# A change to a kernel

A Trainium2 kernel in raw Bass. Each change is traced through the code before it is run; then its result is given, and at the end why.

## The inputs

From the reference program:

~~~python
kernel_name = 'mk_xattn_ffn_d2_seqx_r8_77e9d5'
~~~

The reference program's inputs, by name, type and shape:

~~~text
x: float32 [4, 256, 256]
itok_BxS_13_99985: int32 [4, 256]
ctx_2048: float32 [4, 256, 256]
L0_ffn_weight: bfloat16 [256, 256]
L1_xattn_Wq: float32 [256, 256]
L1_xattn_bq: float32 [256]
L1_xattn_Wkv: float32 [256, 512]
L1_xattn_bkv: float32 [512]
L1_xattn_Wp: float32 [256, 256]
L1_xattn_bp: float32 [256]
L1_ffn_weight: float32 [256, 256]
L1_ffn_bias: float32 [256]
~~~

## The kernel

This version passes the check below. Parts that the changes do not touch are left out, as marked.

~~~python
from contextlib import ExitStack
import concourse.bass as bass
from concourse import mybir
P = 128
F32 = mybir.dt.float32
BF16 = mybir.dt.bfloat16
I16 = mybir.dt.int16
I32 = mybir.dt.int32
F16 = mybir.dt.float16
ALU = mybir.AluOpType
ACT = mybir.ActivationFunctionType
AX = mybir.AxisListType
EPS = 1e-5
ROUND = 1.5 * 2.0 ** 23
E4M3_MAX = 448.0
E4M3_MIN_NORMAL = 2.0 ** -6
E4M3_ROUND = 1.5 * 2.0 ** 20
LN255 = 5.541263545158426
VOCAB = 12500
FIRST_MAINS = 5
EARLY_NORMS = 3
ROOT_GROUPS = ((0, 1), (1, 3), (3, 5), (5, 7), (7, 8))
QT_BY_DVE = (5, 7)
KEY_PARTS = (7, 10)
KV_FIRST = 5
PARTS = 3
PAIRS = 4
WEIGH_LAG = 6
HALF_UNIT = 2.0 ** 24
DIVIDE_AT = 8
def build(nc, x, tok, ctx_in, w8, wq, bq, wkv, bkv, wp, bp, wt, bt, scratch, out):
    T = x.shape[0] * x.shape[1]
    D = x.shape[2]
    NT = T // P
    NK = ctx_in.shape[0] * ctx_in.shape[1]
    KT = NK // P
    E = ctx_in.shape[0]
    C = D // P
    H = 16
    HD = D // H
    NP = H // 2
    PER = VOCAB // E
    SCALE = 1.0 / HD ** 0.5
# ... lines 44 to 48 left out
    with ExitStack() as st:
        def sb(name, shape, dt=F32):
            return st.enter_context(nc.sbuf_tensor(name, shape, dt))
        def sem(name):
            return st.enter_context(nc.semaphore(name))
# ... lines 54 to 86 left out
        ctxT = sb("ctxT", [P, C, NK])
        wkv_s = sb("wkv_s", [P, C, 2 * D])
# ... lines 89 to 92 left out
        bkv_b = sb("bkv_b", [P, 2 * D])
# ... lines 94 to 102 left out
        kv = sb("kv", [P, KT, 2 * D])
        kmax = sb("kmax", [P, KT, H])
        kscale = sb("kscale", [P, KT, H])
        kinv = sb("kinv", [P, KT, H])
        kq = sb("kq", [P, KT, H, HD])
        krest = sb("krest", [P, KT, H, HD])
        ksplit = sb("ksplit", [P, KT * H, 4, HD], BF16)
# ... lines 110 to 147 left out
        G = 2
        NG = NT // G
# ... lines 150 to 167 left out
        linv = sb("linv", [P, H])
        att = krest[:, :, :, :].rearrange("p t h d -> p t (h d)")
        attT = sb("attT", [P, 2, 2 * C, P])
        x4 = vq
        ps = st.enter_context(nc.psum_tensor("ps", [P, 8, 512], F32))
        TRB = [4, 5]
        KVB = [6, 7]
        NS = 3
        PV_BANKS = [6, 7, 6]
        ld_ctx = [sem("ld_ctx0"), sem("ld_ctx1")]
        ld_tok, ld_wkv, ld_bkv = sem("ld_tok"), sem("ld_wkv"), sem("ld_bkv")
        ld_w8, ld_wt, ld_wq, ld_wp, ld_b = sem("ld_w8"), sem("ld_wt"), sem("ld_wq"), sem("ld_wp"), sem("ld_b")
        gathered = [sem(f"gathered{t}") for t in range(NT)]
        stored = sem("stored")
        consts, idents = sem("consts"), sem("idents")
# ... lines 183 to 186 left out
        sched_ready, extra_ready = sem("sched_ready"), sem("extra_ready")
        ctxT_full, ctxT_ready = sem("ctxT_full"), sem("ctxT_ready")
        kv_full, kv_ready = sem("kv_full"), sem("kv_ready")
        wide_full, wide_used = sem("wide_full"), sem("wide_used")
        w_ready = sem("w_ready")
        sums1_ready, rstd_ready, h_ready, h_late = sem("sums1_ready"), sem("rstd_ready"), sem("h_ready"), sem("h_late")
        sums2_ready, rstd2, h2_ready = sem("sums2_ready"), sem("rstd2"), sem("h2_ready")
        sums3_ready, rstd3, h3_ready = sem("sums3_ready"), sem("rstd3"), sem("h3_ready")
        sums4_ready, rstd4, h4_ready = sem("sums4_ready"), sem("rstd4"), sem("h4_ready")
        hT_full, hT_ready, z_full = sem("hT_full"), sem("hT_ready"), sem("z_full")
        gates_ready, gu_ready, guT_full, guT_ready = sem("gates_ready"), sem("gu_ready"), sem("guT_full"), sem("guT_ready")
        y_full, y_added = sem("y_full"), sem("y_added")
        kround, kd_ready, krest1 = sem("kround"), sem("kd_ready"), sem("krest1")
        khi, kmid, klo = sem("khi"), sem("kmid"), sem("klo")
        keys_turned = [sem(f"keys_turned{r}") for r in range(KT)]
        vmax_ready, vdiag_ready, vn_ready, vals_ready = sem("vmax_ready"), sem("vdiag_ready"), sem("vn_ready"), sem("vals_ready")
        scaled_wp = sem("scaled_wp")
        hmax_ready, hinv_ready, hdiv_ready = sem("hmax_ready"), sem("hinv_ready"), sem("hdiv_ready")
        h8_ready, h8T_full, h8T_ready = sem("h8_ready"), sem("h8T_full"), sem("h8T_ready")
# ... lines 206 to 215 left out
        def pair_turned(eng, t, w):
            eng.wait_ge(turned[w % PAIRS], t * (16 * (NP // PAIRS)) + 16 * (w // PAIRS + 1))
        def prob_of(w):
            return (prob_low if w % PAIRS < 2 else prob_high)[:, w % 2, :]
        def before(t, u, d=1):
            return (t, u - d) if u >= d else (t - 1, u - d + H)
        def count(t, u):
            return t * H + (u + 1)
        def first_tile(t):
            return t == 0
        def score_buffer(k, u):
            return (k * H + u) % NS
        def score_banks(k, u):
            first = 2 * score_buffer(k, u)
            return ps[:, first:first + 2, :].rearrange("p a n -> p (a n)")
        def tiles(engine, body):
            for t in range(NT):
                body(t, t % NS)
        job_list = [("main", t) for t in range(FIRST_MAINS)] + [("extra", e) for e in range(1, E)]
        job_list += [("main", t) for t in range(FIRST_MAINS, NT)]
        JOBS = len(job_list)
        def sums_step(t):
            return FIRST_MAINS + E + t // 2
        def wait_h(eng, t):
            if t < EARLY_NORMS:
                eng.wait_ge(h_ready, t + 1)
            else:
                eng.wait_ge(h_late, t - EARLY_NORMS + 1)
        def tiles_at(step):
            return [t for t in range(NT) if sums_step(t) == step]
        TURN_BANKS = [4, 5, 2, 3]
        PRODUCT_BANKS = [0, 1, 6, 7]
        block = st.enter_context(nc.Block())
        @block.sync
        def _(sp):
# ... lines 251 to 257 left out
            for b_s, b in ((bq_b, bq), (bp_b, bp), (bt_b, bt)):
                sp.dma_start(b_s[:, :], b.partition_broadcast(P)).then_inc(ld_b, 16)
            sp.wait_ge(consts, 6)
            sp.wait_ge(klo, 1)
            for r in range(KT):
                sp.dma_start_transpose(keysT[:, :, r * P:(r + 1) * P],
                                       ksplit[:, r * H:(r + 1) * H, :, :].rearrange("p a s d -> p (a s d)")).then_inc(
                                           keys_turned[r], 16)
            def attention(t, k):
                for w in range(NP):
                    sp.wait_ge(exp_done, count(t, 2 * w + 1))
                    if not (first_tile(t) and w < PAIRS):
                        sp.wait_ge(pv_done, count(*before(t, 2 * w + 1, 2 * PAIRS)))
                    sp.dma_start_transpose(probT[:, w % PAIRS, :, :], prob_of(w)).then_inc(turned[w % PAIRS], 16)
# ... lines 272 to 274 left out
        def _(pool):
            n = [0]
            def step(ins):
                n[0] += 1
                ins.then_inc(pool_done, 1)
                pool.wait_ge(pool_done, n[0])
            g = nc.gpsimd
            g.memset(identf[:, :], 0.0).then_inc(consts, 1)
            g.memset(identb[:, :], 0.0).then_inc(consts, 1)
            g.memset(onesf[:, :], 1.0).then_inc(consts, 1)
            g.memset(half[:, :], -0.5).then_inc(consts, 1)
            g.memset(ln255[:, :], LN255).then_inc(consts, 1)
            pool.wait_ge(consts, 5)
            for m in (identf, identb):
                g.affine_select(out=m[:, :], in_=m[:, :], compare_op=ALU.not_equal, fill=1.0, base=0,
# ... lines 290 to 294 left out
            g.iota(id_parts_i[:, :, 1, :], [[1, NT], [0, NT]], base=0, channel_multiplier=0).then_inc(rowid_ready, 1)
            g.iota(rowid_i[:, 0, :], [[P, NT]], base=0, channel_multiplier=1).then_inc(rowid_ready, 1)
            g.iota(rowid_i[:, 1, :], [[P, NT]], base=0, channel_multiplier=0).then_inc(rowid_ready, 1)
            pool.wait_ge(rowid_ready, 5)
            g.tensor_copy(id_parts[:, :, :, :], id_parts_i[:, :, :, :]).then_inc(rowid_ready, 1)
            g.tensor_copy(rowid[:, :, :], rowid_i[:, :, :]).then_inc(rowid_ready, 1)
            def gather(t):
                g.indirect_dma_start(xs[:, t, :], None, x_rows,
                                     bass.IndirectOffsetOnAxis(ap=token_of[:, t:t + 1], axis=0)).then_inc(gathered[t], 16)
            def inverse_root(lo, hi, signal=None):
                step(g.tensor_scalar(vareps[:, lo:hi], mv[:, lo:hi, 1], EPS, None, ALU.add))
                root = g.tensor_tensor(rstd[:, lo:hi], vareps[:, lo:hi], half[:, 0:hi - lo], ALU.pow)
                if signal is None:
                    step(root)
                else:
                    root.then_inc(signal, 1)
            def first_root(lo, hi):
                pool.wait_ge(sums1_ready, hi)
                if lo < EARLY_NORMS:
                    inverse_root(lo, hi, rstd_ready)
                    return
                inverse_root(lo, hi)
                for t in range(lo, hi):
                    root = g.tensor_scalar(nmr[:, t:t + 1], mv[:, t, 0:1], rstd[:, t:t + 1], -1.0, ALU.mult, ALU.mult)
                root.then_inc(rstd_ready, 1)
            pool.wait_ge(token_ready, 1)
            for t in range(3):
                gather(t)
            for k, (lo, hi) in enumerate(ROOT_GROUPS):
                first_root(lo, hi)
                for t in range(2 * k + 3, min(2 * k + 5, NT)):
                    gather(t)
            for t in range(NT):
                wait_h(pool, t)
            pool.wait_ge(sched_ready, 1)
            for e in range(E - 1):
                b = pool.value_load(start_tile[0:1, e:e + 1], min_val=0, max_val=NT - 1)
                g.tensor_copy(extra_h[:, e, :], hs[:, b, :]).then_inc(extra_ready, 1)
                g.tensor_copy(extra_mask[:, e:e + 1], extra[:, e, b].unsqueeze(1)).then_inc(extra_ready, 1)
            g.memset(ksplit[:, :, PARTS, :], 0.0).then_inc(consts, 1)
            k3 = krest[:, :, :, :].rearrange("p r h d -> p (r h) d")
            pool.wait_ge(kround, 2)
            g.tensor_tensor(krest[:, :, :, :], kq[:, :, :, :],
                            kscale[:, :, :].unsqueeze(3).broadcast_to([P, KT, H, HD]), ALU.mult).then_inc(kd_ready, 1)
            pool.wait_ge(khi, 2)
            g.tensor_tensor(k3, k3, ksplit[:, :, 0, :], ALU.subtract).then_inc(krest1, 1)
            for t in range(0, NT, 2):
                pool.wait_ge(sums2_ready, t + 2)
                inverse_root(t, t + 2)
                for i in range(t, t + 2):
                    g.tensor_scalar(nmr[:, i:i + 1], mv[:, i, 0:1], rstd[:, i:i + 1], -1.0,
                                    ALU.mult, ALU.mult).then_inc(rstd2, 1)
            pool.wait_ge(kmid, 2)
            g.tensor_tensor(ksplit[:, :, 2, :], k3, ksplit[:, :, 1, :], ALU.subtract).then_inc(klo, 1)
            pool.wait_ge(wide_used, 5)
            g.tensor_tensor(vq[:, :, :], kv[:, :, D:2 * D],
                            vinv[:, :].unsqueeze(1).broadcast_to([P, KT, D]), ALU.mult).then_inc(vn_ready, 1)
            for k in range(2):
                pool.wait_ge(sums3_ready, k + 1)
                inverse_root(k * NT // 2, (k + 1) * NT // 2, rstd3)
            def exp_bias(t, u):
                pool.wait_ge(max_ready, count(t, u))
                if not (first_tile(t) and u < 4):
                    pool.wait_ge(exp_done, count(*before(t, u, 4)))
                slot = slice(u % 4, u % 4 + 1)
                g.tensor_scalar(ebias[:, slot], nmax[:, slot], qcur[:, u:u + 1], LN255,
                                ALU.mult, ALU.add).then_inc(bias_ready, 1)
            def attention(t, k):
                if not first_tile(t):
                    pool.wait_ge(bias_ready, t * H)
                g.tensor_copy(qcur[:, :], qscale[:, t, :]).then_inc(qcur_ready, 1)
                pool.wait_ge(qcur_ready, t + 1)
                for u in range(H):
                    exp_bias(t, u)
                    if u == H // 2:
                        g.tensor_tensor(xs[:, t, :], xs[:, t, :], bp_b[:, :], ALU.add).then_inc(x3b_ready, 1)
            pool.wait_ge(ld_b, 48)
            pool.wait_ge(qinv_ready, 2)
            tiles(pool, attention)
            def fourth_root(g2):
                pool.wait_ge(sums4_ready, g2 + 1)
                inverse_root(G * g2, G * g2 + G, rstd4)
            def scatter_output(g2):
                pool.wait_ge(x4_ready, g2 + 1)
                for t in range(G * g2, G * g2 + G):
                    g.indirect_dma_start(out_rows, bass.IndirectOffsetOnAxis(ap=token_of[:, t:t + 1], axis=0),
                                         x4[:, t, :], None).then_inc(stored, 16)
# ... lines 382 to 400 left out
            def copy_hT(j):
                act.wait_ge(hT_full, j + 1)
                if j >= 2:
                    act.wait_ge(z_full, j - 1)
                a.copy(hT[:, j % 2, 0:C, :], ps[:, TRB[0], 0:D].rearrange("p (c q) -> p c q", c=C)).then_inc(hT_ready, 1)
            def gates(j):
                act.wait_ge(z_full, j + 1)
                if j >= 2:
                    act.wait_ge(gu_ready, j - 1)
                a.activation(sig[:, j % 2, :], ps[:, j % 2, 0:D], ACT.Sigmoid).then_inc(gates_ready, 1)
                a.activation(square[:, j % 2, :], ps[:, j % 2, 0:D], ACT.Square).then_inc(gates_ready, 1)
            def copy_guT(j):
                act.wait_ge(guT_full, j + 1)
                if j >= 2:
                    act.wait_ge(y_full, j - 1)
                a.copy(guT[:, j % 2, :, :], ps[:, TRB[1], 0:D].rearrange("p (c q) -> p c q", c=C)).then_inc(guT_ready, 1)
            def first_norm(t):
                act.wait_ge(rstd_ready, [k for k, (lo, hi) in enumerate(ROOT_GROUPS) if lo <= t < hi][0] + 1)
                a.activation(hs[:, t, :], xs[:, t, :], ACT.Identity, bias=nmr[:, t:t + 1],
                             scale=rstd[:, t:t + 1]).then_inc(h_late, 1)
            def second_norm(t):
                act.wait_ge(rstd2, t + 1)
                a.activation(hs[:, t, :], xs[:, t, :], ACT.Identity, bias=nmr[:, t:t + 1],
                             scale=rstd[:, t:t + 1]).then_inc(h2_ready, 1)
            def key_parts(s):
                k3 = krest[:, :, :, :].rearrange("p r h d -> p (r h) d")
                for i, (need, done) in enumerate(((kd_ready, khi), (krest1, kmid))):
                    if s - KEY_PARTS[i] in (0, 1):
                        rows = slice((s - KEY_PARTS[i]) * KT * H // 2, (s - KEY_PARTS[i] + 1) * KT * H // 2)
                        act.wait_ge(need, 1)
                        a.copy(ksplit[:, rows, i, :], k3[:, rows, :]).then_inc(done, 1)
# ... lines 432 to 451 left out
            def copy_h8(g):
                act.wait_ge(h8T_full, g + 1)
                if g >= 2:
                    act.wait_ge(o8_full, g - 1)
                a.copy(h8T[:, g % 2, :, :].rearrange("p c q -> p (c q)"),
                       ps[:, 6 + g % 2, :].bitcast(BF16)[:, 0:G * D]).then_inc(h8T_ready, 1)
            def scale_o8(g):
                act.wait_ge(o8_full, g + 1)
                if g >= 2:
                    act.wait_ge(x2_ready, g - 1)
                a.activation(o8[:, g % 2, :], ps[:, g % 2, :], ACT.Copy, scale=sab[:, 0:1]).then_inc(o8_ready, 1)
# ... lines 463 to 467 left out
            def copy_group(g, full, dst, bank, free_after, signal):
                act.wait_ge(full, g + 1)
                if g >= 2:
                    act.wait_ge(free_after, g - 1)
                a.copy(dst[:, g % 2, :, :].rearrange("p c q -> p (c q)"), ps[:, bank, :]).then_inc(signal, 1)
# ... lines 473 to 484 left out
            def head_exp(t, k, u):
                w = u // 2
                act.wait_ge(bias_ready, count(t, u))
                if u % 2 == 0 and not (first_tile(t) and w < PAIRS):
                    pair_turned(act, *((t, w - PAIRS) if w >= PAIRS else (t - 1, w - PAIRS + NP)))
                a.activation(prob_of(w)[:, (u % 2) * NK:(u % 2 + 1) * NK], score_banks(k, u), ACT.Exp,
                             bias=ebias[:, u % 4:u % 4 + 1], scale=qscale[:, t, u:u + 1],
                             accum_out=lsum[:, t, u:u + 1]).then_inc(exp_done, 1)
            def attention(t, k):
                for u in range(H):
                    head_exp(t, k, u)
            tiles(act, attention)
            def copy_att(g):
                copy_group(g, attT_full, attT, TURN_BANKS[g], proj_full, attT_ready)
            def copy_h4(g):
                copy_group(g, h4T_full, hT, TURN_BANKS[g], tern_full, h4T_ready)
# ... lines 501 to 509 left out
        def _(dve):
            v = nc.vector
            n = [0]
            def step(ins):
                n[0] += 1
                ins.then_inc(dve_done, 1)
                dve.wait_ge(dve_done, n[0])
# ... lines 517 to 557 left out
            v.tensor_scalar(start_tile[:, :], start_tile[:, :], P.bit_length() - 1, None,
                            ALU.arith_shift_right).then_inc(sched_ready, 1)
            wide_uses = [0]
            def wide_wait():
                wide_uses[0] += 1
                dve.wait_ge(wide_full, wide_uses[0])
            def wide_free(ins):
                ins.then_inc(wide_used, 1)
                dve.wait_ge(wide_used, wide_uses[0])
            def fp8_round(t, e, q, signal):
                step(v.tensor_scalar(e.bitcast(I32), t.bitcast(I32), 0x7F800000, None, ALU.bitwise_and))
                step(v.tensor_scalar(e, e, E4M3_MIN_NORMAL, E4M3_ROUND, ALU.max, ALU.mult))
                step(v.tensor_tensor(t, t, e, ALU.add))
                v.tensor_tensor(q, t, e, ALU.subtract).then_inc(signal, 1)
            def weights(r):
                if r == 0:
                    dve.wait_ge(ld_w8, 16)
                    v.tensor_reduce(wamax[:, :], w8_s[:, :, :], AX.XY, ALU.max,
                                    apply_absolute_value=True).then_inc(w_ready, 1)
                if r == 1:
                    wide_wait()
                    wide_free(v.tensor_reduce(w1[:, 0:1], ps[0:1, 5, 0:P], AX.X, ALU.max))
                    v.tensor_scalar(w1[:, 1:2], w1[:, 0:1], 1.0 / E4M3_MAX, 1e-12, ALU.mult, ALU.max).then_inc(w_ready, 1)
                if r == 3:
                    wide_wait()
                    wide_free(v.tensor_copy(w8scale[:, :], ps[:, 5, 0:1]))
                    step(v.reciprocal(w8inv[:, :], w8scale[:, :]))
                    step(v.tensor_scalar(w8t[:, :], w8_s[:, :, :].rearrange("p c n -> p (c n)"), w8inv[:, 0:1], None, ALU.mult))
                    fp8_round(w8t[:, :], w8e[:, :], w8q[:, :, :].rearrange("p c n -> p (c n)"), w_ready)
                if r == KT - 1:
                    wide_wait()
                    wide_free(v.tensor_copy(w8T[:, :, :].rearrange("p c n -> p (c n)"),
                                            ps[:, 7, :].bitcast(BF16)[:, 0:C * D]))
            def add_kv(r):
                dve.wait_ge(kv_full, r + 1)
                v.tensor_tensor(kv[:, r, :], ps[:, KVB[r % 2], :], bkv_b[:, :], ALU.add).then_inc(kv_ready, 1)
            def first_sums(t):
                dve.wait_ge(gathered[t], 16)
                step(v.bn_stats(stats[:, t, :], xs[:, t, :]))
                v.bn_aggr(mv[:, t, :], stats[:, t, :]).then_inc(sums1_ready, 1)
            def first_norm(t):
                dve.wait_ge(rstd_ready, 1 if t == 0 else 2)
                v.tensor_scalar(hs[:, t, :], xs[:, t, :], mv[:, t, 0:1], rstd[:, t:t + 1],
                                ALU.subtract, ALU.mult).then_inc(h_ready, 1)
            weights(0)
            dve.wait_ge(ld_bkv, 16)
            add_kv(0)
            add_kv(1)
            first_sums(0)
            weights(1)
            add_kv(2)
            first_sums(1)
            first_norm(0)
            add_kv(3)
            first_sums(2)
            weights(3)
            first_norm(1)
            first_norm(2)
            add_kv(4)
            kk = kv[:, :, 0:D].rearrange("p r (h d) -> p r h d", d=HD)
            def background(s):
                for t in ((3,), (4, 5), (6,), (7,))[s] if s < 4 else ():
                    first_sums(t)
                if s < KT - KV_FIRST:
                    add_kv(s + KV_FIRST)
                if s == 5:
                    weights(KT - 1)
                if s == 3:
                    dve.wait_ge(kv_ready, KT)
                    step(v.tensor_reduce(kmax[:, :, :], kk, AX.X, ALU.max, apply_absolute_value=True))
                    step(v.tensor_scalar(kscale[:, :, :], kmax[:, :, :], 1.0 / 127.0, 1e-8, ALU.mult, ALU.max))
                    step(v.reciprocal(kinv[:, :, :], kscale[:, :, :]))
                if s in (4, 5):
                    part = slice((s - 4) * KT // 2, (s - 3) * KT // 2)
                    step(v.tensor_tensor(kq[:, part, :, :], kk[:, part, :, :],
                                         kinv[:, part, :].unsqueeze(3).broadcast_to([P, KT // 2, H, HD]), ALU.mult))
                    k2 = kq[:, part, :, :].rearrange("p r h d -> p (r h d)")
                    v.tensor_scalar(k2, k2, ROUND, ROUND, ALU.add, ALU.subtract).then_inc(kround, 1)
                if s in (7, 8):
                    c = s - 7
                    v.tensor_reduce(vmax[:, c * P:(c + 1) * P], kv[:, :, D + c * P:D + (c + 1) * P].rearrange("p r c -> p c r"),
                                    AX.X, ALU.max, apply_absolute_value=True).then_inc(vmax_ready, 1)
                if s == 6:
                    dve.wait_ge(ld_wt, 16)
                    step(v.tensor_reduce(thr[:, :], wt_s[:, :, :], AX.X, ALU.add, apply_absolute_value=True))
                    v.tensor_scalar(nthr[:, :], thr[:, :], 1.0 / D, -0.7, ALU.mult, ALU.mult)
                    step(v.tensor_scalar(thr[:, :], thr[:, :], 1.0 / D, 0.7, ALU.mult, ALU.mult))
                    for c in range(C):
                        last = v.tensor_scalar(wlow[:, c, :], wt_s[:, c, :], nthr[:, c:c + 1], None, ALU.is_lt)
                    step(last)
                    for c in range(C):
                        last = v.scalar_tensor_tensor(wtern[:, c, :], wt_s[:, c, :], thr[:, c:c + 1], wlow[:, c, :],
                                                      ALU.is_gt, ALU.subtract)
                    last.then_inc(w_ready, 1)
                if s == 10:
                    wide_wait()
                    wide_free(v.tensor_reduce(vmaxT[:, :], ps[:, 7, 0:D].rearrange("p (c q) -> p c q", c=C),
                                              AX.X, ALU.max))
                    step(v.tensor_scalar(vscT[:, :], vmaxT[:, :], 1.0 / 127.0, 1e-8, ALU.mult, ALU.max))
                    step(v.reciprocal(vinvT[:, :], vscT[:, :]))
                    for c in range(C):
                        last = v.tensor_scalar(vdiag[:, c, :], identf[:, :], vinvT[:, c:c + 1], None, ALU.mult)
                    last.then_inc(vdiag_ready, 1)
                if s == JOBS + 1:
                    wide_wait()
                    wide_free(v.tensor_copy(vinv[:, :], ps[:, 7, 0:D]))
                if s == 11:
                    dve.wait_ge(ld_wp, 16)
                    for c in range(C):
                        last = v.tensor_scalar(wp_s[:, c, :], wp_s[:, c, :], vscT[:, c:c + 1], HALF_UNIT, ALU.mult, ALU.mult)
                    last.then_inc(scaled_wp, 1)
                if s == JOBS + 2:
                    wide_wait()
                    wide_free(v.tensor_copy(wtT[:, :, :].rearrange("p c n -> p (c n)"), ps[:, 7, :]))
            def largest_h(t):
                dve.wait_ge(h2_ready, t + 1)
                v.tensor_reduce(hmax[:, t:t + 1], hs[:, t, :], AX.X, ALU.max,
                                apply_absolute_value=True).then_inc(hmax_ready, 1)
            def gate(j):
                dve.wait_ge(gates_ready, 2 * j + 2)
                if j >= 2:
                    dve.wait_ge(guT_full, j - 1)
                v.tensor_tensor(gu[:, j % 2, :], square[:, j % 2, :], sig[:, j % 2, :], ALU.mult).then_inc(gu_ready, 1)
            def add_expert(j):
                y = ps[:, 2 + j % 2, 0:D]
                dve.wait_ge(y_full, j + 1)
                kind, which = job_list[j]
                if kind == "extra":
                    dve.wait_ge(extra_ready, 2 * which)
                    row, rows_mask = xs[:, first_tiles[which - 1], :], extra_mask[:, which - 1:which]
                else:
                    row, rows_mask = xs[:, which, :], is_main[:, which:which + 1]
                v.scalar_tensor_tensor(row, y, rows_mask, row, ALU.mult, ALU.add).then_inc(y_added, 1)
                dve.wait_ge(y_added, j + 1)
            def second_sums(t):
                step(v.bn_stats(stats[:, t, :], xs[:, t, :]))
                v.bn_aggr(mv[:, t, :], stats[:, t, :]).then_inc(sums2_ready, 1)
            dve.wait_ge(sched_ready, 1)
            first_tiles = [dve.value_load(start_tile[0:1, e:e + 1], min_val=0, max_val=NT - 1) for e in range(E - 1)]
            for s in range(JOBS + 2):
                if s < JOBS:
                    gate(s)
                if s >= 2:
                    add_expert(s - 2)
                for t in tiles_at(s):
# ... lines 703 to 712 left out
            wide_free(v.tensor_reduce(h1[:, 0:1], ps[0:1, 7, 0:P], AX.X, ALU.max))
            v.tensor_scalar(h1[:, 1:2], h1[:, 0:1], 1.0 / E4M3_MAX, 1e-12, ALU.mult, ALU.max).then_inc(hmax_ready, 1)
            wide_wait()
            wide_free(v.tensor_copy(hscale[:, :], ps[:, 7, 0:1]))
            v.tensor_tensor(sab[:, :], hscale[:, :], w8scale[:, :], ALU.mult)
            v.reciprocal(hinv[:, :], hscale[:, :]).then_inc(hinv_ready, 1)
            def tokens_of(a, g):
                return a[:, G * g:G * g + G, :].rearrange("p t d -> p (t d)")
# ... lines 721 to 743 left out
            def norm_tiles(lo, hi, signal):
                for t in range(lo, hi):
                    v.tensor_scalar(hs[:, t, :], xs[:, t, :], mv[:, t, 0:1], rstd[:, t:t + 1],
                                    ALU.subtract, ALU.mult).then_inc(signal, 1)
            def group_sums(g):
                for t in range(G * g, G * g + G):
                    v.bn_stats(stats[:, t, :], xs[:, t, :]).then_inc(dve_done, 1)
                n[0] += G
                dve.wait_ge(dve_done, n[0])
                for t in range(G * g, G * g + G):
                    last = v.bn_aggr(mv[:, t, :], stats[:, t, :])
                return last
# ... lines 756 to 770 left out
            def head_max(t, k, u):
                dve.wait_ge(s_full, count(t, u))
                if not (first_tile(t) and u < 4):
                    dve.wait_ge(bias_ready, count(*before(t, u, 4)))
                v.tensor_reduce(nmax[:, u % 4:u % 4 + 1], score_banks(k, u), AX.X, ALU.max,
                                negate=True).then_inc(max_ready, 1)
# ... lines 777 to 806 left out
            def invert_sums(t):
                dve.wait_ge(exp_done, count(t, H - 1))
                v.reciprocal(linv[:, :], lsum[:, t, :]).then_inc(linv_ready, 1)
            def divide(t, k):
                dve.wait_ge(linv_ready, t + 1)
                dve.wait_ge(pv_done, count(t, H - 1))
                v.tensor_tensor(att[:, t, :].rearrange("p (h d) -> p h d", d=HD),
                                ps[:, PV_BANKS[k % NS], 0:D].rearrange("p (h d) -> p h d", d=HD),
                                linv[:, :].unsqueeze(2).broadcast_to([P, H, HD]), ALU.mult).then_inc(att_ready, 1)
            def attention(t, k):
                for u in range(H):
                    if not (first_tile(t) and u < 2):
                        head_max(t, k, u)
                    if u == 1 and not first_tile(t):
                        invert_sums(t - 1)
                    if u == DIVIDE_AT and not first_tile(t):
                        divide(t - 1, k - 1)
            tiles(dve, attention)
            invert_sums(NT - 1)
            def fourth_norm(g):
                dve.wait_ge(rstd4, g + 1)
                norm_tiles(G * g, G * g + G, h4_ready)
                step(v.tensor_tensor(x4[:, G * g:G * g + G, :], xs[:, G * g:G * g + G, :],
                                     bt_b[:, :].unsqueeze(1).broadcast_to([P, G, D]), ALU.add))
            def add_projection(g):
                dve.wait_ge(proj_full, g + 1)
                step(v.tensor_tensor(tokens_of(xs, g), ps[:, PRODUCT_BANKS[g], :], tokens_of(xs, g), ALU.add))
                group_sums(g).then_inc(sums4_ready, 1)
            def add_ternary(g):
                dve.wait_ge(tern_full, g + 1)
                v.tensor_tensor(tokens_of(x4, g), ps[:, PRODUCT_BANKS[g], :], tokens_of(x4, g), ALU.add).then_inc(x4_ready, 1)
# ... lines 838 to 852 left out
        def _(pe):
# ... lines 854 to 864 left out
            def turn_ctx(g):
                pe.wait_ge(ld_ctx[g], 16)
                for c in range(C):
                    for r in range(4):
                        last = m.transpose(ps[:, 2 * g + c, r * P:(r + 1) * P], ctx[:, 4 * g + r, c * P:(c + 1) * P],
                                           identf[:, :])
                    last.then_inc(ctxT_full, 1)
# ... lines 872 to 877 left out
            turn_ctx(1)
            def weights(r):
                wide = ps[:, 5, :]
                if r == 1:
                    pe.wait_ge(w_ready, 1)
                    pe.wait_ge(sched_ready, 1)
                    m.transpose(wide[0:1, 0:P], wamax[:, 0:1], identf[:, :]).then_inc(wide_full, 1)
                if r == 2:
                    pe.wait_ge(w_ready, 2)
                    pe.wait_ge(wide_used, 1)
                    m.matmul(wide[:, 0:1], onesf[0:1, :], w1[:, 1:2], start=True, stop=True).then_inc(wide_full, 1)
                if r == KT - 1:
                    pe.wait_ge(w_ready, 3)
                    pe.wait_ge(kv_ready, KT)
                    pe.wait_ge(wide_used, 2)
                    for c in range(C):
                        for i in range(C):
                            last = m.transpose(ps[:, 7, :].bitcast(BF16)[:, i * D + c * P:i * D + (c + 1) * P],
                                               w8q[:, c, i * P:(i + 1) * P], identb[:, :])
                    last.then_inc(wide_full, 1)
            pe.wait_ge(ld_wkv, 16)
            def keys_values(r):
                pe.wait_ge(ctxT_ready, 4 if r >= 4 else 2)
                if r >= 2:
                    pe.wait_ge(kv_ready, r - 1)
                for c in range(C):
                    last = m.matmul(ps[:, KVB[r % 2], :], ctxT[:, c, r * P:(r + 1) * P], wkv_s[:, c, :],
                                    start=(c == 0), stop=(c == C - 1))
                last.then_inc(kv_full, 1)
            def expert_hT(j):
                kind, which = job_list[j]
                if kind == "extra":
                    pe.wait_ge(extra_ready, 2 * which - 1)
                    h = extra_h[:, which - 1, :]
                else:
                    wait_h(pe, which)
                    h = hs[:, which, :]
                if j >= 1:
                    pe.wait_ge(hT_ready, j)
                for c in range(C):
                    last = m.transpose(ps[:, TRB[0], c * P:(c + 1) * P], h[:, c * P:(c + 1) * P], identf[:, :])
                last.then_inc(hT_full, 1)
            def expert_of(j):
                kind, which = job_list[j]
                return which if kind == "extra" else tile_experts[which]
            def expert_z(j):
                pe.wait_ge(hT_ready, j + 1)
                if j >= 2:
                    pe.wait_ge(gates_ready, 2 * (j - 1))
                for c in range(C):
                    last = m.matmul(ps[:, j % 2, 0:D], hT[:, j % 2, c, :], ctxT_e[:, c, expert_of(j), :],
                                    start=(c == 0), stop=(c == C - 1))
                last.then_inc(z_full, 1)
            def expert_gu(j):
                pe.wait_ge(gu_ready, j + 1)
                if j >= 1:
                    pe.wait_ge(guT_ready, j)
                else:
                    pe.wait_ge(wide_used, 2)
                for c in range(C):
                    last = m.transpose(ps[:, TRB[1], c * P:(c + 1) * P], gu[:, j % 2, c * P:(c + 1) * P], identf[:, :])
                last.then_inc(guT_full, 1)
            def expert_y(j):
                pe.wait_ge(guT_ready, j + 1)
                if j >= 2:
                    pe.wait_ge(y_added, j - 1)
                for c in range(C):
                    last = m.matmul(ps[:, 2 + j % 2, 0:D], guT[:, j % 2, c, :], ctxT_e[:, c, expert_of(j), :],
                                    start=(c == 0), stop=(c == C - 1))
                last.then_inc(y_full, 1)
            def background(s):
                if s < KT - KV_FIRST:
                    keys_values(s + KV_FIRST)
                if s == 4:
                    weights(KT - 1)
                if s == 9:
                    pe.wait_ge(vmax_ready, 2)
                    for c in range(C):
                        last = m.transpose(ps[:, 7, c * P:(c + 1) * P], vmax[:, c * P:(c + 1) * P], identf[:, :])
                    last.then_inc(wide_full, 1)
                if s == 11:
                    pe.wait_ge(vdiag_ready, 1)
                    pe.wait_ge(wide_used, 4)
                    for c in range(C):
                        last = m.matmul(ps[:, 7, c * P:(c + 1) * P], onesf[:, :], vdiag[:, c, :], start=True, stop=True)
                    last.then_inc(wide_full, 1)
                if s == JOBS + 2:
                    pe.wait_ge(w_ready, 4)
                    pe.wait_ge(wide_used, 5)
                    for c in range(C):
                        for i in range(C):
                            last = m.transpose(ps[:, 7, i * D + c * P:i * D + (c + 1) * P],
                                               wtern[:, c, i * P:(i + 1) * P], identf[:, :])
                    last.then_inc(wide_full, 1)
            for r in range(KV_FIRST - 1):
                keys_values(r)
                if r in (1, 2):
                    weights(r)
            ctxT_e = ctxT[:, :, :].rearrange("p c (e d) -> p c e d", e=E)
            pe.wait_ge(sched_ready, 1)
            tile_experts = [pe.value_load(tile_expert[0:1, t:t + 1], min_val=0, max_val=E - 1) for t in range(NT)]
            expert_hT(0)
            keys_values(KV_FIRST - 1)
            for s in range(JOBS + 2):
                if 1 <= s and s + 1 < JOBS:
                    expert_hT(s + 1)
                if s < JOBS:
                    expert_z(s)
                if s == 0:
# ... lines 987 to 993 left out
            pe.wait_ge(hmax_ready, NT + 1)
            pe.wait_ge(wide_used, 6)
            m.transpose(ps[0:1, 7, 0:P], hmax1[:, 0:1], identf[:, :]).then_inc(wide_full, 1)
            pe.wait_ge(hmax_ready, NT + 2)
            pe.wait_ge(wide_used, 7)
            m.matmul(ps[:, 7, 0:1], onesf[0:1, :], h1[:, 1:2], start=True, stop=True).then_inc(wide_full, 1)
            pe.wait_ge(wide_used, 8)
            def h8_turn(g):
                pe.wait_ge(h8_ready, g + 1)
                if g >= 2:
                    pe.wait_ge(h8T_ready, g - 1)
                h8t = ps[:, 6 + g % 2, :].bitcast(BF16)
                for c in range(G * C):
                    last = m.transpose(h8t[:, c * P:(c + 1) * P], h8[:, g % 2, c * P:(c + 1) * P], identb[:, :])
                last.then_inc(h8T_full, 1)
            def h8_product(g):
                pe.wait_ge(h8T_ready, g + 1)
                if g >= 2:
                    pe.wait_ge(o8_ready, g - 1)
                for i in range(G):
                    for c in range(C):
                        last = m.matmul(ps[:, g % 2, i * D:(i + 1) * D], h8T[:, g % 2, i * C + c, :], w8T[:, c, :],
                                        start=(c == 0), stop=(c == C - 1))
                last.then_inc(o8_full, 1)
# ... lines 1018 to 1024 left out
            def turn_group(g, src, bank, need, full):
                pe.wait_ge(need, G * g + G)
                for t in range(G * g, G * g + G):
                    for c in range(C):
                        k = (t % G) * C + c
                        last = m.transpose(ps[:, bank, k * P:(k + 1) * P], src[:, t, c * P:(c + 1) * P], identf[:, :])
                last.then_inc(full, 1)
            def product_group(g, lhs, w, bank, need, full):
                pe.wait_ge(need, g + 1)
                for i in range(G):
                    for c in range(C):
                        last = m.matmul(ps[:, bank, i * D:(i + 1) * D], lhs[:, g % 2, i * C + c, :], w[:, c, :],
                                        start=(c == 0), stop=(c == C - 1))
                last.then_inc(full, 1)
# ... lines 1039 to 1043 left out
            def scores(t, k, u):
                if not (first_tile(t) and u < NS):
                    pe.wait_ge(exp_done, count(*before(t, u, NS)))
                bank = 2 * score_buffer(k, u)
                rows = slice(u % 2 * P // 2, (u % 2 + 1) * P // 2)
                for b in range(2):
                    last = m.matmul(ps[:, bank + b, :], qT[rows, t, u // 2, :], keysT[rows, u // 2, 512 * b:512 * b + 512],
                                    start=True, stop=True)
                last.then_inc(s_full, 1)
# ... lines 1053 to 1065 left out
            def weigh(t, k, u):
                pair_turned(pe, t, u // 2)
                if u == 0 and k % NS == 0 and not first_tile(t):
                    pe.wait_ge(att_ready, t)
                if u == 0 and k % NS == 2:
                    pe.wait_ge(att_ready, t - 1)
                out = ps[:, PV_BANKS[k % NS], u * HD:(u + 1) * HD]
                for r in range(KT):
                    last = m.matmul(out, probT[:, (u // 2) % PAIRS, (u % 2) * KT + r, :].bitcast(F16), vals[:, r, u * HD:(u + 1) * HD],
                                    start=(r == 0), stop=(r == KT - 1))
                last.then_inc(pv_done, 1)
            def attention(t, k):
                final = t == NT - 1
                for u in range(H):
                    if u + NS < H:
                        scores(t, k, u + NS)
                    elif not final:
                        scores(t + 1, k + 1, u + NS - H)
                    if u >= WEIGH_LAG:
                        weigh(t, k, u - WEIGH_LAG)
                    elif not first_tile(t):
                        weigh(t - 1, k - 1, u - WEIGH_LAG + H)
            def att_turn(g):
                turn_group(g, att, TURN_BANKS[g], att_ready, attT_full)
            def project(g):
                product_group(g, attT, wp_s, PRODUCT_BANKS[g], attT_ready, proj_full)
            def h4_turn(g):
                pe.wait_ge(attT_ready, g + 1)
                turn_group(g, hs, TURN_BANKS[g], h4_ready, h4T_full)
            def ternary(g):
                pe.wait_ge(sums4_ready, g + 1)
                product_group(g, hT, wtT, PRODUCT_BANKS[g], h4T_ready, tern_full)
# ... lines 1098 to 1102 left out
            def late_weigh(u):
                weigh(NT - 1, NT - 1, u)
# ... lines 1105 to 1126 left out
_NAMES = ["x", "itok_BxS_13_99985", "ctx_2048", "L0_ffn_weight", "L1_xattn_Wq", "L1_xattn_bq", "L1_xattn_Wkv",
          "L1_xattn_bkv", "L1_xattn_Wp", "L1_xattn_bp", "L1_ffn_weight", "L1_ffn_bias"]
def kernel(**inputs):
# ... lines 1130 to 1134 left out
    for name in _NAMES:
        a = np.ascontiguousarray(inputs[name])
        arrays[f"in_{name}"] = a
        args.append(nc.dram_tensor(f"in_{name}", a.shape, mybir.dt.from_np(a.dtype), kind="ExternalInput").ap())
    shape = inputs["x"].shape
    out = nc.dram_tensor("out_0", shape, mybir.dt.float32, kind="ExternalOutput").ap()
    scratch = nc.dram_tensor("scratch", (shape[0] * shape[1], shape[2] + 1), mybir.dt.float32, kind="Internal").ap()
# ... lines 1142 to 1145 left out
~~~

## The check

Each version is built for the chip and then run in the instruction-level simulator with its race detector on. The run must end, and the outputs must be finite and agree with the reference within bounds. A version can fail by a data race, a semaphore race, a deadlock, NaN or inf, wrong values, a read of memory that it has not written, or a refusal by the build. The simulator fills memory that was never written with NaN and refuses most reads of bytes that still belong to an earlier tile. The race detector takes semaphore waits and drains, with what follows from them, as order. Queue order serves between TensorE's matmuls and transposes, except in the row-tile case below; on another engine it does not order a compute instruction's write after an earlier compute instruction's read, whatever the distance. It also counts as data races, when nothing orders them, two engines on one PSUM bank and 32-partition quadrant, reads included; two matmuls from different row tiles of one tiling mode into one bank and quadrant; and two Pool instructions in which different Q7 cores both read or both write the same 16 partitions, the cores being counted from each operand's start partition. A wait on an engine's compute instruction covers its earlier compute instructions. Most reads of SBUF or PSUM bytes last written under another tensor's name are refused, padding included.

## Change 1, to the kernel above

~~~diff
--- before.py
+++ after.py
@@ -21,8 +21,8 @@
 EARLY_NORMS = 3
 ROOT_GROUPS = ((0, 1), (1, 3), (3, 5), (5, 7), (7, 8))
 QT_BY_DVE = (5, 7)
-KEY_PARTS = (7, 10)
-KV_FIRST = 5
+KEY_PARTS = (8, 10)
+GATHERS_FIRST = 5
 PARTS = 3
 PAIRS = 4
 WEIGH_LAG = 6
@@ -171,7 +171,7 @@
         x4 = vq
         ps = st.enter_context(nc.psum_tensor("ps", [P, 8, 512], F32))
         TRB = [4, 5]
-        KVB = [6, 7]
+        KVB = [6, 7, 2, 3]
         NS = 3
         PV_BANKS = [6, 7, 6]
         ld_ctx = [sem("ld_ctx0"), sem("ld_ctx1")]
@@ -196,7 +196,7 @@
         hT_full, hT_ready, z_full = sem("hT_full"), sem("hT_ready"), sem("z_full")
         gates_ready, gu_ready, guT_full, guT_ready = sem("gates_ready"), sem("gu_ready"), sem("guT_full"), sem("guT_ready")
         y_full, y_added = sem("y_full"), sem("y_added")
-        kround, kd_ready, krest1 = sem("kround"), sem("kd_ready"), sem("krest1")
+        kinv_ready, kdiv, kround, kd_ready, krest1 = sem("kinv_ready"), sem("kdiv"), sem("kround"), sem("kd_ready"), sem("krest1")
         khi, kmid, klo = sem("khi"), sem("kmid"), sem("klo")
         keys_turned = [sem(f"keys_turned{r}") for r in range(KT)]
         vmax_ready, vdiag_ready, vn_ready, vals_ready = sem("vmax_ready"), sem("vdiag_ready"), sem("vn_ready"), sem("vals_ready")
@@ -298,6 +298,7 @@
             pool.wait_ge(rowid_ready, 5)
             g.tensor_copy(id_parts[:, :, :, :], id_parts_i[:, :, :, :]).then_inc(rowid_ready, 1)
             g.tensor_copy(rowid[:, :, :], rowid_i[:, :, :]).then_inc(rowid_ready, 1)
+            g.memset(ksplit[:, :, PARTS, :], 0.0).then_inc(consts, 1)
             def gather(t):
                 g.indirect_dma_start(xs[:, t, :], None, x_rows,
                                      bass.IndirectOffsetOnAxis(ap=token_of[:, t:t + 1], axis=0)).then_inc(gathered[t], 16)
@@ -318,12 +319,15 @@
                     root = g.tensor_scalar(nmr[:, t:t + 1], mv[:, t, 0:1], rstd[:, t:t + 1], -1.0, ALU.mult, ALU.mult)
                 root.then_inc(rstd_ready, 1)
             pool.wait_ge(token_ready, 1)
-            for t in range(3):
+            for t in range(GATHERS_FIRST):
                 gather(t)
-            for k, (lo, hi) in enumerate(ROOT_GROUPS):
+            first_root(*ROOT_GROUPS[0])
+            gather(GATHERS_FIRST)
+            gather(GATHERS_FIRST + 1)
+            first_root(*ROOT_GROUPS[1])
+            gather(GATHERS_FIRST + 2)
+            for lo, hi in ROOT_GROUPS[2:]:
                 first_root(lo, hi)
-                for t in range(2 * k + 3, min(2 * k + 5, NT)):
-                    gather(t)
             for t in range(NT):
                 wait_h(pool, t)
             pool.wait_ge(sched_ready, 1)
@@ -331,8 +335,13 @@
                 b = pool.value_load(start_tile[0:1, e:e + 1], min_val=0, max_val=NT - 1)
                 g.tensor_copy(extra_h[:, e, :], hs[:, b, :]).then_inc(extra_ready, 1)
                 g.tensor_copy(extra_mask[:, e:e + 1], extra[:, e, b].unsqueeze(1)).then_inc(extra_ready, 1)
-            g.memset(ksplit[:, :, PARTS, :], 0.0).then_inc(consts, 1)
             k3 = krest[:, :, :, :].rearrange("p r h d -> p (r h) d")
+            kk = kv[:, :, 0:D].rearrange("p r (h d) -> p r h d", d=HD)
+            pool.wait_ge(kinv_ready, 1)
+            for i in range(2):
+                part = slice(i * KT // 2, (i + 1) * KT // 2)
+                g.tensor_tensor(kq[:, part, :, :], kk[:, part, :, :],
+                                kinv[:, part, :].unsqueeze(3).broadcast_to([P, KT // 2, H, HD]), ALU.mult).then_inc(kdiv, 1)
             pool.wait_ge(kround, 2)
             g.tensor_tensor(krest[:, :, :, :], kq[:, :, :, :],
                             kscale[:, :, :].unsqueeze(3).broadcast_to([P, KT, H, HD]), ALU.mult).then_inc(kd_ready, 1)
@@ -590,7 +599,7 @@
                                             ps[:, 7, :].bitcast(BF16)[:, 0:C * D]))
             def add_kv(r):
                 dve.wait_ge(kv_full, r + 1)
-                v.tensor_tensor(kv[:, r, :], ps[:, KVB[r % 2], :], bkv_b[:, :], ALU.add).then_inc(kv_ready, 1)
+                v.tensor_tensor(kv[:, r, :], ps[:, KVB[r % 4], :], bkv_b[:, :], ALU.add).then_inc(kv_ready, 1)
             def first_sums(t):
                 dve.wait_ge(gathered[t], 16)
                 step(v.bn_stats(stats[:, t, :], xs[:, t, :]))
@@ -600,44 +609,48 @@
                 v.tensor_scalar(hs[:, t, :], xs[:, t, :], mv[:, t, 0:1], rstd[:, t:t + 1],
                                 ALU.subtract, ALU.mult).then_inc(h_ready, 1)
             weights(0)
+            dve.wait_ge(sched_ready, 1)
+            first_tiles = [dve.value_load(start_tile[0:1, e:e + 1], min_val=0, max_val=NT - 1) for e in range(E - 1)]
             dve.wait_ge(ld_bkv, 16)
-            add_kv(0)
-            add_kv(1)
+            for r in range(3):
+                add_kv(r)
             first_sums(0)
             weights(1)
-            add_kv(2)
+            add_kv(3)
             first_sums(1)
             first_norm(0)
-            add_kv(3)
+            add_kv(4)
+            add_kv(5)
             first_sums(2)
-            weights(3)
+            add_kv(6)
+            first_sums(3)
+            add_kv(7)
             first_norm(1)
             first_norm(2)
-            add_kv(4)
+            first_sums(4)
             kk = kv[:, :, 0:D].rearrange("p r (h d) -> p r h d", d=HD)
             def background(s):
-                for t in ((3,), (4, 5), (6,), (7,))[s] if s < 4 else ():
-                    first_sums(t)
-                if s < KT - KV_FIRST:
-                    add_kv(s + KV_FIRST)
+                if s < 3:
+                    first_sums(s + 5)
+                if s == 1:
+                    weights(3)
                 if s == 5:
                     weights(KT - 1)
-                if s == 3:
+                if s == 0:
                     dve.wait_ge(kv_ready, KT)
                     step(v.tensor_reduce(kmax[:, :, :], kk, AX.X, ALU.max, apply_absolute_value=True))
                     step(v.tensor_scalar(kscale[:, :, :], kmax[:, :, :], 1.0 / 127.0, 1e-8, ALU.mult, ALU.max))
-                    step(v.reciprocal(kinv[:, :, :], kscale[:, :, :]))
-                if s in (4, 5):
-                    part = slice((s - 4) * KT // 2, (s - 3) * KT // 2)
-                    step(v.tensor_tensor(kq[:, part, :, :], kk[:, part, :, :],
-                                         kinv[:, part, :].unsqueeze(3).broadcast_to([P, KT // 2, H, HD]), ALU.mult))
+                    v.reciprocal(kinv[:, :, :], kscale[:, :, :]).then_inc(kinv_ready, 1)
+                if s in (5, 6):
+                    part = slice((s - 5) * KT // 2, (s - 4) * KT // 2)
+                    dve.wait_ge(kdiv, s - 4)
                     k2 = kq[:, part, :, :].rearrange("p r h d -> p (r h d)")
                     v.tensor_scalar(k2, k2, ROUND, ROUND, ALU.add, ALU.subtract).then_inc(kround, 1)
-                if s in (7, 8):
-                    c = s - 7
+                if s in (2, 3):
+                    c = s - 2
                     v.tensor_reduce(vmax[:, c * P:(c + 1) * P], kv[:, :, D + c * P:D + (c + 1) * P].rearrange("p r c -> p c r"),
                                     AX.X, ALU.max, apply_absolute_value=True).then_inc(vmax_ready, 1)
-                if s == 6:
+                if s == 7:
                     dve.wait_ge(ld_wt, 16)
                     step(v.tensor_reduce(thr[:, :], wt_s[:, :, :], AX.X, ALU.add, apply_absolute_value=True))
                     v.tensor_scalar(nthr[:, :], thr[:, :], 1.0 / D, -0.7, ALU.mult, ALU.mult)
@@ -649,7 +662,7 @@
                         last = v.scalar_tensor_tensor(wtern[:, c, :], wt_s[:, c, :], thr[:, c:c + 1], wlow[:, c, :],
                                                       ALU.is_gt, ALU.subtract)
                     last.then_inc(w_ready, 1)
-                if s == 10:
+                if s == 6:
                     wide_wait()
                     wide_free(v.tensor_reduce(vmaxT[:, :], ps[:, 7, 0:D].rearrange("p (c q) -> p c q", c=C),
                                               AX.X, ALU.max))
@@ -658,10 +671,10 @@
                     for c in range(C):
                         last = v.tensor_scalar(vdiag[:, c, :], identf[:, :], vinvT[:, c:c + 1], None, ALU.mult)
                     last.then_inc(vdiag_ready, 1)
-                if s == JOBS + 1:
+                if s == 10:
                     wide_wait()
                     wide_free(v.tensor_copy(vinv[:, :], ps[:, 7, 0:D]))
-                if s == 11:
+                if s == 8:
                     dve.wait_ge(ld_wp, 16)
                     for c in range(C):
                         last = v.tensor_scalar(wp_s[:, c, :], wp_s[:, c, :], vscT[:, c:c + 1], HALF_UNIT, ALU.mult, ALU.mult)
@@ -692,8 +705,6 @@
             def second_sums(t):
                 step(v.bn_stats(stats[:, t, :], xs[:, t, :]))
                 v.bn_aggr(mv[:, t, :], stats[:, t, :]).then_inc(sums2_ready, 1)
-            dve.wait_ge(sched_ready, 1)
-            first_tiles = [dve.value_load(start_tile[0:1, e:e + 1], min_val=0, max_val=NT - 1) for e in range(E - 1)]
             for s in range(JOBS + 2):
                 if s < JOBS:
                     gate(s)
@@ -897,11 +908,11 @@
                     last.then_inc(wide_full, 1)
             pe.wait_ge(ld_wkv, 16)
             def keys_values(r):
-                pe.wait_ge(ctxT_ready, 4 if r >= 4 else 2)
-                if r >= 2:
-                    pe.wait_ge(kv_ready, r - 1)
+                pe.wait_ge(ctxT_ready, 4 if r >= 2 else 2)
+                if r >= 4:
+                    pe.wait_ge(kv_ready, r - 3)
                 for c in range(C):
-                    last = m.matmul(ps[:, KVB[r % 2], :], ctxT[:, c, r * P:(r + 1) * P], wkv_s[:, c, :],
+                    last = m.matmul(ps[:, KVB[r % 4], :], ctxT[:, c, r * P:(r + 1) * P], wkv_s[:, c, :],
                                     start=(c == 0), stop=(c == C - 1))
                 last.then_inc(kv_full, 1)
             def expert_hT(j):
@@ -941,21 +952,22 @@
                 pe.wait_ge(guT_ready, j + 1)
                 if j >= 2:
                     pe.wait_ge(y_added, j - 1)
+                else:
+                    pe.wait_ge(kv_ready, KT)
                 for c in range(C):
                     last = m.matmul(ps[:, 2 + j % 2, 0:D], guT[:, j % 2, c, :], ctxT_e[:, c, expert_of(j), :],
                                     start=(c == 0), stop=(c == C - 1))
                 last.then_inc(y_full, 1)
             def background(s):
-                if s < KT - KV_FIRST:
-                    keys_values(s + KV_FIRST)
-                if s == 4:
+                if s == 3:
                     weights(KT - 1)
-                if s == 9:
+                if s == 5:
                     pe.wait_ge(vmax_ready, 2)
+                    pe.wait_ge(wide_used, 3)
                     for c in range(C):
                         last = m.transpose(ps[:, 7, c * P:(c + 1) * P], vmax[:, c * P:(c + 1) * P], identf[:, :])
                     last.then_inc(wide_full, 1)
-                if s == 11:
+                if s == 8:
                     pe.wait_ge(vdiag_ready, 1)
                     pe.wait_ge(wide_used, 4)
                     for c in range(C):
@@ -969,15 +981,20 @@
                             last = m.transpose(ps[:, 7, i * D + c * P:i * D + (c + 1) * P],
                                                wtern[:, c, i * P:(i + 1) * P], identf[:, :])
                     last.then_inc(wide_full, 1)
-            for r in range(KV_FIRST - 1):
-                keys_values(r)
-                if r in (1, 2):
-                    weights(r)
-            ctxT_e = ctxT[:, :, :].rearrange("p c (e d) -> p c e d", e=E)
+            keys_values(0)
+            keys_values(1)
             pe.wait_ge(sched_ready, 1)
             tile_experts = [pe.value_load(tile_expert[0:1, t:t + 1], min_val=0, max_val=E - 1) for t in range(NT)]
+            ctxT_e = ctxT[:, :, :].rearrange("p c (e d) -> p c e d", e=E)
+            keys_values(2)
+            keys_values(3)
+            weights(1)
+            keys_values(4)
+            weights(2)
+            keys_values(5)
+            keys_values(6)
             expert_hT(0)
-            keys_values(KV_FIRST - 1)
+            keys_values(7)
             for s in range(JOBS + 2):
                 if 1 <= s and s + 1 < JOBS:
                     expert_hT(s + 1)
~~~

### Trace

1. The diff, in order.
 - `KEY_PARTS` 7→8 for the first part. `KV_FIRST` goes, `GATHERS_FIRST = 5` comes.
 - `KVB` grows to banks 6, 7, 2, 3.
 - New semaphores `kinv_ready`, `kdiv`.
 - Pool: the `ksplit` zero memset moves up, gathers are reordered, and the `kq` product arrives on Pool.
 - DVE: `value_load` moves up, `add_kv` all in the prologue, `weights(3)` to s=1, kmax/kscale/kinv to s=0, rounding to 5 and 6, vmax to 2 and 3, wtern to 7, vmaxT to 6, vinv to 10, wp_s to 8.
 - PE: `keys_values` waits and banks, `expert_y` gets `kv_ready`, background steps move to 3, 5 and 8, new prologue order.

2. Sizes. `ctxT[:, c, ...]` viewed as `(e d)` with `turn_ctx` taking 4 blocks per group gives KT=8. With banks of 512 = 2D, D=256, C=2, E=4. Root groups end at 8, so NT=8. JOBS = 5+3+3 = 11.

3. KV banks. r = 0..7 maps to 6, 7, 2, 3, 6, 7, 2, 3. Does r=4 overwrite bank 6 before it is read? It waits `kv_ready >= 1`, which is `add_kv(0)`. r=5 waits 2 (bank 7), r=6 waits 3 (bank 2), r=7 waits 4 (bank 3). Banks 2 and 3 held the `turn_ctx(1)` output. r=2 and r=3 now wait `ctxT_ready >= 4`, the full count of copies. Both uses close.

4. Banks 2 and 3 are also `ps[:, 2 + j % 2, 0:D]` in `expert_y`. For j=0 and 1 the new `pe.wait_ge(kv_ready, KT)` puts `add_kv(6)` and `add_kv(7)` before the write. For j>=2 `y_added` serves. Bank 7 in `weights(KT - 1)` keeps its `kv_ready, KT` wait.

5. Prologue, DVE against PE.
 - `add_kv(0..2)` need three products; these need only ctx copies.
 - `weights(1)` needs PE `weights(1)`, after `keys_values(3)`, with `w_ready >= 1` met.
 - `add_kv(4)` needs `kv_ready >= 1`.
 - PE `weights(2)` needs `w_ready >= 2` and `wide_used >= 1`, both from DVE `weights(1)`.
 - `add_kv(7)` comes behind PE `expert_hT(0)`, which waits `h_ready >= 1`. DVE ran `first_norm(0)` earlier, after root group (0,1), which needs only `sums1_ready >= 1`.
 - `first_norm(1)` needs group (1,3), so three sums; these precede it.
 No cycle.

6. Gathers. Pool issues 0..4, then 5 and 6 after the first root, 7 after the second. Group (3,5) needs five sums, all in the prologue. Group (5,7) needs seven, reached at s=1. Group (7,8) needs eight, reached at s=2. Each sum comes no later than before, so ACT `first_norm` waits are not starved. Every gather has its own semaphore.

7. Wide uses. DVE takes 1 in `weights(1)`, 2 at s=1, 3 at s=5, 4 at s=6, 5 at s=10, 6 at s=13. PE increments `wide_full` at `weights(1)`, `weights(2)`, s=3, s=5, s=8, s=13. The order matches. PE s=3 waits `w_ready >= 3` (DVE s=1) and `wide_used >= 2`. PE s=5 writes bank 7 after `wide_used >= 3`, DVE's copy into `w8T`. PE s=8 waits `wide_used >= 4`, the vmaxT read. Bank 7 is ordered throughout.

8. Does PE background(5), waiting on DVE background(5), close a cycle? DVE needs z(5) for `gate(5)` and y(3) for `add_expert(3)`. `expert_z(s)` is printed ahead. The positions of `expert_gu`, `expert_y` and `background` lie in left-out lines 987-993. The usual order, background last, has no cycle; the printed lines show none.

9. `expert_gu(0)` waits `wide_used >= 2`, now given at DVE s=1 behind `gate(1)`. `gate(1)` needs z(1) and ACT `gates(1)`. If PE takes gu(0) at s=1, `expert_z(1)` precedes it. ACT would have to run `copy_guT(0)` before `gates(1)` to stop here; the ACT loop is left out. This stays a risk only.

10. The `kq` handover. Pool waits `kinv_ready >= 1`, incremented by the reciprocal. DVE waited `kv_ready, KT` before kmax, and the kscale write is stepped, so `kv`, `kinv` and `kscale` are complete for Pool. Pool writes rows 0..3 (`kdiv` 1), then rows 4..7 (`kdiv` 2). DVE at s=5 waits `s - 4 = 1`, at s=6 waits 2, and rounds the same half in place. The halves are disjoint. Pool then waits `kround >= 2` before reading all of `kq`. All operands are SBUF, legal on Pool, each with three free dims, as the adjacent `krest` product also has. Every operand starts at partition 0, so Q7 cores keep their own partitions.

11. Does Pool reach that product before DVE s=5 needs it? It first needs every h, and issues the copies that raise `extra_ready`. The last sum is at DVE s=2 and ACT's norm follows root 5. Job 5 itself (hT(5) at PE s=4) already needs the first extra copy, so nothing new depends on DVE s=5.

12. Key parts. `kround` reaches 2 at DVE s=6, then Pool gives `kd_ready`. ACT copies at s=8, 9 (`khi` 2); Pool gives `krest1`; ACT copies at s=10, 11 (`kmid` 2). Can Pool's wait for `khi` block `rstd2`? `sums_step(0)` is 9, so a `second_norm(0)` on ACT before step 9's key part would be needed. The call positions are left out; the printed timing does not force that.

13. Pool's `vq` product waits `wide_used >= 5`, now DVE s=10, where vinv is written. Pool has already passed `sums2_ready >= 8`, reached at s=12, so it does not run much earlier than before.

14. Other moved reads. vmax at s=2, 3 follows the s=0 `kv_ready` wait; `vmax_ready` is 2 before PE s=5. wp_s at s=8 uses vscT, stepped at s=6. PE s=8 reads vdiag after `vdiag_ready`. wtern at s=7 makes `w_ready` 4, after the 3 of s=1. `value_load` follows `sched_ready`. `consts` still ends at 6, and its early memset writes only slot `PARTS` of `ksplit`, covered for SP by `klo` and `consts, 6`.

15. The definitions of `w8t`, `w8e`, `vq` and `xs` are in left-out lines. `weights(3)` at s=1 could now overlap Pool's `kq` write only if they shared bytes; nothing printed shows that.

16. Weighing. No printed line gives a race, starvation or wrong value. The riskiest new access is Pool's write of `kq` with DVE's in-place rounding, closed by `dve.wait_ge(kdiv, s - 4)`. Next are banks 2 and 3, closed by `pe.wait_ge(kv_ready, KT)`. What remains is a deadlock through the left-out step orders. The forecast is a pass.

Verdict before the run: it passes the check (chance of passing: 80 in 100).

### Result

The version passed the check.

## Why change 1 passed

A near version produced NaN or inf:

~~~text
NonfiniteError: ps has 115 nan elements, 0.17547607421875%
~~~

From that version to this one:

~~~diff
--- before.py
+++ after.py
@@ -964,4 +964,5 @@
                 if s == 5:
                     pe.wait_ge(vmax_ready, 2)
+                    pe.wait_ge(wide_used, 3)
                     for c in range(C):
                         last = m.transpose(ps[:, 7, c * P:(c + 1) * P], vmax[:, c * P:(c + 1) * P], identf[:, :])
~~~

The tightest new place is PSUM bank 7 at PE step 5. `weights(KT - 1)` puts the transposed `w8q` there at PE step 3, and DVE copies it into `w8T` only at its step 5. The `vmax` transposes reuse the bank at PE step 5.

Before the change they ran at step 9 behind `pe.wait_ge(vmax_ready, 2)`. Those increments came at DVE steps 7 and 8, after the copy and its `wide_free`. Now they come at DVE steps 2 and 3, before the copy, so this wait no longer covers the reader. The added `pe.wait_ge(wide_used, 3)` does: the third increment is the copy's own completion.

The near version lacks only that line. C*D = 512 bf16 and D = 256 fp32 both fill the same 1024 bytes per partition. The message names no pair, but 115 / 65536 is 0.17547607421875 %, and 128 x 512 = 65536 is the size of the copy's bf16 view. Likely, then, DVE read fp32 maxima as bf16. The low half of a word is arbitrary and has an all-ones exponent about once in 256, so about 128 of 32768 such halves would be expected.

The rule comes from the code: a PSUM bank and quadrant that another engine has read may be rewritten only when waits or drains, with what follows from them, prove the last reader complete, as a wait on a later compute instruction of its engine also does. The PSUM page asks for semaphore guards by bank for the chip.

The trace in hindsight. Step 7 decided it: "PE s=5 writes bank 7 after `wide_used >= 3`". It did not say that `vmax_ready` had lost its cover, and step 16 ranked `kq` and banks 2 and 3 above this.
Step 5, "these need only ctx copies", is false: `pe.wait_ge(ld_wkv, 16)` precedes all three products and `pe.wait_ge(sched_ready, 1)` the third.
Step 6, "Each sum comes no later than before", is false in queue order: `first_sums(0)` now follows three `add_kv` calls, formerly two, and `first_sums(2)` six, formerly four.
Steps 8, 9, 12 and 15 rested on left-out lines or a guess; the pass settles their deadlock and alias doubts for the simulator only.

To carry over. When a producer step moves earlier in a software pipeline, check whether its semaphore also stood in for an older reader of the PSUM bank that its consumer overwrites, and look for a wait on that reader's own completion.
